# A change to a kernel

A Trainium2 kernel in raw Bass. Each change is traced through the code before it is run; then its result is given, and at the end why.

## The inputs

From the reference program:

~~~python
kernel_name = 'mk_early_fusion_d2_tok_img256_r4_1a2104'
~~~

The reference program's inputs, by name, type and shape:

~~~text
x: float32 [128, 1, 224, 224]
txt: float32 [128, 32, 64]
L0_tok_W: float32 [7, 64]
L0_tok_b: float32 [64]
L0_attn_ln_w: float32 [64]
L0_attn_ln_b: float32 [64]
L0_attn_Wu: float32 [64, 128]
L0_attn_bu: float32 [128]
L0_attn_Wv: float32 [64, 128]
L0_attn_bv: float32 [128]
L0_attn_Wbase: float32 [64, 128]
L0_attn_bbase: float32 [128]
L0_attn_q_w: float32 [1, 128]
L0_attn_q_b: float32 [1, 128]
L0_attn_k_w: float32 [1, 128]
L0_attn_k_b: float32 [1, 128]
L0_attn_w_rel: float32 [2047]
L0_attn_Wo: float32 [128, 64]
L0_attn_bo: float32 [64]
L0_ffn_hl_w: float32 [4, 16, 64]
L0_ffn_hl_b: float32 [4, 16]
L0_ffn_wq: float32 [4, 4, 16, 16]
L0_ffn_wk: float32 [4, 16, 16]
L0_ffn_wv: float32 [4, 16, 16]
L0_ffn_gate_w: float32 [4, 4, 64]
L0_ffn_gate_b: float32 [4, 4]
L0_ffn_ln_g: float32 [16]
L0_ffn_ln_b: float32 [16]
L0_ffn_fc1_w: float32 [16, 16]
L0_ffn_fc1_b: float32 [16]
L0_ffn_fc2_w: float32 [16, 16]
L0_ffn_fc2_b: float32 [16]
L0_ffn_fnorm_g: float32 [16]
L0_ffn_fnorm_b: float32 [16]
L0_ffn_fgate_w: float32 [4, 64]
L1_attn_Wk: float32 [64, 64]
L1_attn_Wv: float32 [64, 64]
L1_attn_Wr: float32 [64, 64]
L1_attn_Wo: float32 [64, 64]
L1_attn_Wk_ffn: float32 [64, 256]
L1_attn_Wv_ffn: float32 [256, 64]
L1_attn_Wr_ffn: float32 [64, 64]
L1_attn_g1: float32 [64]
L1_attn_b1: float32 [64]
L1_attn_g2: float32 [64]
L1_attn_b2: float32 [64]
L1_attn_spatial_decay: float32 [64]
L1_attn_spatial_first: float32 [64]
L1_ffn_Wr: float32 [64, 64]
L1_ffn_br: float32 [64]
L1_ffn_W1: float32 [64, 64, 128]
L1_ffn_b1: float32 [64, 128]
L1_ffn_W2: float32 [64, 128, 64]
L1_ffn_b2: float32 [64, 64]
~~~

## The kernel

This version passes the check below. Parts that the changes do not touch are left out, as marked.

~~~python
from contextlib import ExitStack
import numpy as np
import concourse.bass as bass
from concourse import mybir
F32 = mybir.dt.float32
BF16 = mybir.dt.bfloat16
U32 = mybir.dt.uint32
ALU = mybir.AluOpType
ACT = mybir.ActivationFunctionType
AX_X = mybir.AxisListType.X
ds = bass.ds
B, IMG, TXT, D = 128, 224, 32, 64
GRID = 8
NTOK = GRID * GRID + TXT
P = 128
G = 4
NG = B // G
GC = G * D
FC = (G // 2) * NTOK
# ... lines 20 to 22 left out
NX = 64
SLOT = 128
NBLK = 2 * B * NTOK // SLOT + NX
# ... lines 26 to 35 stand in the diff
    eng.wait_ge(sem, value)
def grouped(eng, n, *stages, unroll=2):
    lmax = max(lag for lag, _ in stages)
    lo = -(-(lmax + 2) // unroll) * unroll
    def step(t, first, last):
        for lag, stage in stages:
            if isinstance(t, int) and not first <= t - lag < last:
                continue
            stage(t - lag, (t - lag) % unroll)
    for t in range(lo):
        step(t, 0, n)
    with eng.Fori(lo // unroll, n // unroll) as turn:
        for u in range(unroll):
            for lag, stage in stages:
                stage(turn * unroll + (u - lag), (u - lag) % unroll)
    for t in range(n, n + lmax):
        step(t, 0, n)
class Link:
    def __init__(self, eng, sem, g, per, at=0):
        self.eng, self.sem, self.base, self.per, self.n = eng, sem, g * per + at, per - at, 0
    def __call__(self, ins):
        self.n += 1
        assert self.n <= self.per
        ins.then_inc(self.sem, 1)
        self.eng.wait_ge(self.sem, self.base + self.n)
def build(nc, t_in, out):
    ctx = ExitStack()
    with ctx:
        def sb(name, shape, dt=F32):
            return ctx.enter_context(nc.sbuf_tensor(name, shape, dt))
        def sem(name):
            return ctx.enter_context(nc.semaphore(name))
        class Arena:
            def __init__(self, tile):
                self.tile, self.at = tile, 0
            def __call__(self, name, shape):
                n = int(np.prod(shape[1:]))
                t = self.tile[0:shape[0], self.at:self.at + n]
                self.at += n
                assert self.at <= self.tile.shape[1], name
                dims = " ".join(f"d{i}" for i in range(len(shape) - 1))
                sizes = {f"d{i}": v for i, v in enumerate(shape[1:])}
                return t if len(shape) == 2 else t.rearrange(f"p ({dims}) -> p {dims}", **sizes)
        PS = ctx.enter_context(nc.psum_tensor("PS", [P, 8, 512], F32))
# ... lines 80 to 82 left out
        H = sb("H", [NTOK, B * D])
        XR = sb("XR", [P, B * D])
        ident = sb("ident", [P, P])
        loads, late_loads, zeroed = [], [], []
        def weight(name, shape, *parts):
            w = sb(name, shape)
            for where, src in parts:
                loads.append((w[where], src))
            return w
# ... lines 92 to 94 left out
        every = slice(None)
# ... lines 96 to 162 left out
        def spread(v, reps, n):
            return bass.AP(v.tensor, v.offset, [[0, reps], [1, n]])
# ... lines 165 to 177 left out
        c_g1, c_b1, c_g2, c_b2, c_w, c_u = (both("c_" + n, t_in["L1_attn_" + n]) for n in
                                            ("g1", "b1", "g2", "b2", "spatial_decay", "spatial_first"))
        c_start = tabs("c_start", [P, FC])
        c_decay = tabs("c_decay", [P, FC])
        d_wr = diagonal("d_wr", t_in["L1_ffn_Wr"])
# ... lines 183 to 192 stand in the diff
        t0, ta, tb, tc, td = (Arena(arena) for _ in range(5))
        ximg = t0("ximg", [RB, 2, G, 2, IMG])
        Y1 = XR[0:RB, :].rearrange("p (c r n) -> p c r n", c=2, r=4)
# ... lines 196 to 199 left out
        ones = sb("ones", [1, P])
        mhalf = sb("mhalf", [P, 16])
        stat = sb("stat", [P, 2, 3, 8])
        rstd = sb("rstd", [P, 2, 8])
        xc = sb("xc", [P, 2, GC])
        sq = sb("sq", [P, 2, GC])
        xn = sb("xn", [P, 2, GC])
        xF = sb("xF", [P, 2, FC])
# ... lines 208 to 272 left out
        w1 = tc("w1", [P, FC])
        w2 = tc("w2", [P, FC])
        w3 = tc("w3", [P, FC])
        w4 = tc("w4", [P, FC])
        sy = tc("sy", [P, FC])
# ... lines 278 to 308 stand in the diff
        img_in = [sem("img_in0"), sem("img_in1")]
        const_set, mask_set = sem("const_set"), sem("mask_set")
        rows_done, rows_kept = sem("rows_done"), sem("rows_kept")
        cols_done, cols_kept = sem("cols_done"), sem("cols_kept")
        wrep_done, gsel_done = sem("wrep_done"), sem("gsel_done")
        tok_done, tok_kept = sem("tok_done"), sem("tok_kept")
        tokT_done, tokT_kept = sem("tokT_done"), sem("tokT_kept")
        hank_done, rope_chain, rope_set = sem("hank_done"), sem("rope_chain"), sem("rope_set")
        ln_chain = sem("ln_chain")
        ln_var, ln_rstd, ln_xn = sem("ln_var"), sem("ln_rstd"), sem("ln_xn")
        ln_xT, ln_xF = sem("ln_xT"), sem("ln_xF")
        a_proj, a_silu = sem("a_proj"), sem("a_silu")
        a_rope, a_kpart, a_ropec = sem("a_rope"), sem("a_kpart"), sem("a_ropec")
        a_qk_done, a_kern, a_kernc = sem("a_qk_done"), sem("a_kern"), sem("a_kernc")
        a_av, a_uo, a_wo_done, a_h = sem("a_av"), sem("a_uo"), sem("a_wo_done"), sem("a_h")
        (b_sx, b_sxF, b_vs, b_vx, b_pad, b_k, b_kk, b_q, b_qk, b_s, b_max, b_sub, b_exp, b_pt, b_ptk, b_av, b_avk, b_bt, b_den, b_o, b_om, b_oT, b_oF, b_gate, b_gd, b_ge, b_gs, b_m1, b_pw1, b_r1, b_hn, b_fxT, b_fxF, b_fc1, b_h1, b_fc2, b_y, b_yT, b_pw2, b_r2, b_fo, b_foT, b_foF, b_fg, b_wd, b_we, b_h, b_chain4, b_chain5) = map(sem, (
            "b_sx b_sxF b_vs b_vx b_pad b_k b_kk b_q b_qk b_s b_max b_sub b_exp b_pt b_ptk b_av b_avk b_bt b_den b_o b_om b_oT b_oF b_gate b_gd b_ge b_gs b_m1 b_pw1 b_r1 b_hn b_fxT b_fxF b_fc1 b_h1 b_fc2 b_y b_yT b_pw2 b_r2 b_fo b_foT b_foF b_fg b_wd b_we b_h b_chain4 b_chain5").split())
        (c_kv, c_kvS, c_chain, c_arg, c_exp, c_sy, c_wod, c_x1, c_x2, c_var2, c_rstd2, c_xn2, c_xT2, c_h2F, c_ff, c_krS, c_kkS, c_r2S, c_vfd, c_fc, c_h, tab_set) = map(sem, (
# ... lines 327 to 334 stand in the diff
        block = ctx.enter_context(nc.Block())
        x_img = t_in["x"].rearrange("(g i) o (c p) w -> g p (i o c) w", i=G, c=2)
        def bank(i, parts, cols):
            return PS[0:parts, i, 0:cols]
        def hgroup(g):
            return H[:, ds(g * GC, GC)]
        def ln_sums(eng, g, u, k):
            c = ln_chain
            c0 = k * NG * 5 + g * 5
            v = hgroup(g).rearrange("p (b d) -> p b d", d=D)
            s = stat[0:NTOK, u, 0, 0:G]
            m = stat[0:NTOK, u, 1, 0:G]
            xcg, sqg = xc[0:NTOK, u, :], sq[0:NTOK, u, :]
            eng.tensor_reduce(s, v, AX_X, ALU.add).then_inc(c, 1)
            eng.wait_ge(c, c0 + 1)
            eng.tensor_scalar(m, s, -1.0 / D, None, ALU.mult).then_inc(c, 1)
            eng.wait_ge(c, c0 + 2)
            eng.tensor_tensor(xcg.rearrange("p (b d) -> p b d", d=D), v,
                              m.unsqueeze(2).broadcast_to([NTOK, G, D]), ALU.add).then_inc(c, 1)
            eng.wait_ge(c, c0 + 3)
            eng.tensor_tensor(sqg, xcg, xcg, ALU.mult).then_inc(c, 1)
            eng.wait_ge(c, c0 + 4)
            eng.tensor_reduce(s, sqg.rearrange("p (b d) -> p b d", d=D), AX_X, ALU.add).then_inc(c, 1)
            eng.wait_ge(c, c0 + 5)
        @block.sync
# ... lines 360 to 366 stand in the diff
                         t_in["txt"].rearrange("b t d -> t b d")).then_inc(txt_in, 16)
            def load_images(g, u):
                wait(sp, rows_done, g - 1)
# ... lines 370 to 393 stand in the diff
                             H[:, c * CH * D:(c + 1) * CH * D].rearrange("p (b d) -> p b d", d=D)).then_inc(out_sem, 16)
            sp.wait_ge(out_sem, 16 * (B // CH))
        @block.tensor
        def _(pe):
# ... lines 398 to 448 left out
            def a_project(g, u):
# ... lines 450 to 459 left out
                for q in range(2):
                    mm = pe.matmul(PS[0:NTOK, V_, q * 256:(q + 1) * 256], xF[:, u, q * NTOK:(q + 1) * NTOK],
                                   a_wv[:, :, :].rearrange("p k e -> p (k e)"), start=False, stop=True,
                                   skip_group_check=True)
# ... lines 464 to 494 left out
            def to_features(src, dst_bank, rows=NTOK):
                for q in range(2):
                    mm = pe.transpose(PS[:, dst_bank, q * NTOK:(q + 1) * NTOK], src[:, q * P:(q + 1) * P],
                                      ident[0:NTOK, 0:NTOK])
                return mm
# ... lines 500 to 655 left out
            def c_transpose2(g, u):
                pe.wait_ge(c_xn2, g + 1)
                wait(pe, c_h2F, g)
                to_features(xn2[:, u, :], T2).then_inc(c_xT2, 1)
# ... lines 660 to 680 left out
            grouped(pe, NG, (1, c_transpose), (3, c_transpose2), (1, c_kvr), (3, c_mix), (2, c_out), (3, c_values))
            pe.wait_ge(c_h, NG)
# ... lines 683 to 721 stand in the diff
                wait(pe, e_h, g - 1)
                for k in range(EB):
                    mm = pe.matmul(PS[:, 2 + u % 2, k * SLOT:(k + 1) * SLOT], wx[0:D + 1, u, k, 0:NHX],
                                   xT[:, u % 2, k * SLOT:(k + 1) * SLOT], start=True, stop=True)
                mm.then_inc(e_up, 1)
            def e_output(g, u):
# ... lines 728 to 736 stand in the diff
        def _(act):
            act.wait_ge(weights_in, 16 * len(loads))
# ... lines 739 to 754 left out
            for k in range(B // 8):
                act.wait_ge(tokT_done, k + 1)
                act.activation(H[0:64, k * 512:(k + 1) * 512], bank(k % 2, 64, 512), ACT.Identity).then_inc(tokT_kept, 1)
            T_, B_, S_, U_, V_ = range(5)
            def a_features(g, u):
                act.wait_ge(ln_xT, g + 1)
                wait(act, a_proj, (g - 1) * 4)
                act.activation(xF[:, u, :], bank(T_, P, FC), ACT.Identity, bias=a_lnb[:, :],
                               scale=a_lnw[:, :]).then_inc(ln_xF, 1)
            def a_silus(g, u):
                wait(act, a_rope, g - 1)
                wait(act, a_uo, g - 1)
                for k, (bk, dst, bias) in enumerate(((B_, Bs, a_bb), (S_, Bw, a_bs), (U_, U, a_bu))):
                    act.wait_ge(a_proj, g * 4 + k + 1)
                    act.activation(dst[:, u, :], bank(bk, P, G * NTOK), ACT.Silu, bias=bias[:, :]).then_inc(a_silu, 1)
# ... lines 770 to 774 left out
            def copy_out(dst, src, **kw):
                return act.activation(dst, src, ACT.Identity, **kw)
# ... lines 777 to 849 left out
            act.wait_ge(tab_set, 3)
            T_, A_, R_, OO, T2, K0, K1, ZZ = range(8)
            def c_features(g, u):
                act.wait_ge(ln_xT, 2 * NG + g + 1)
                wait(act, c_kv, g - 1)
                act.activation(xF[:, u, :], bank(T_, P, FC), ACT.Identity, bias=c_b1[:, :], scale=c_g1[:, :]).then_inc(ln_xF, 1)
# ... lines 856 to 870 left out
            def c_relu2(g, u):
# ... lines 872 to 875 left out
                act.activation(r2S[:, :], PS[0:NTOK, ZZ, 0:GC], ACT.Tanh, scale=0.5).then_inc(c_r2S, 1)
                act.wait_ge(c_krS, g + 1)
                act.activation(kk2[:, :, :], kr[:, :, :], ACT.Square).then_inc(c_kkS, 1)
            grouped(act, NG, (1, c_features), (3, c_features2), (1, c_kvs), (3, c_relu2), (2, c_exps))
            act.wait_ge(c_h, NG)
# ... lines 881 to 908 stand in the diff
            pool.memset(mhalf[:, :], -0.5).then_inc(const_set, 1)
            pool.memset(Vx[:, :, :, :].rearrange("p a b c -> p (a b c)"), 0.0).then_inc(const_set, 1)
# ... lines 911 to 919 left out
            def a_power(g, u):
                pool.wait_ge(ln_var, g + 1)
                wait(pool, ln_xn, g - 1)
                pool.tensor_tensor(rstd[0:NTOK, u, 0:G], stat[0:NTOK, u, 2, 0:G], mhalf[0:NTOK, 0:G],
                                   ALU.pow).then_inc(ln_rstd, 1)
            def a_kparts(g, u):
                pool.wait_ge(a_silu, g * 4 + 2)
                wait(pool, a_rope, g - 1)
                for dst, src, tab in ((ka, Bs, rk[0]), (kb, Bw, rk[1])):
                    pool.tensor_tensor(dst[:, u, :].rearrange("p (b t) -> p b t", b=G),
                                       src[:, u, :].rearrange("p (b t) -> p b t", b=G),
                                       tab[:, :].unsqueeze(1).broadcast_to([P, G, NTOK]), ALU.mult).then_inc(a_kpart, 1)
            grouped(pool, NG, (0, a_power), (1, a_kparts))
            pool.wait_ge(a_h, NG)
            def b_power(g, u):
                pool.wait_ge(ln_var, NG + g + 1)
                wait(pool, ln_xn, NG + g - 1)
                pool.tensor_tensor(rstd[0:NTOK, u, 0:G], stat[0:NTOK, u, 2, 0:G], mhalf[0:NTOK, 0:G],
                                   ALU.pow).then_inc(ln_rstd, 1)
# ... lines 939 to 947 left out
            def b_weigh(g, u):
                pool.wait_ge(b_gs, g + 1)
                wait(pool, b_pw1, g)
                pool.tensor_tensor(M1[:, :].rearrange("p (m d) -> p m d", d=DH),
                                   OT[:, u, :, :].rearrange("p b (m d) -> p (b m) d", d=DH),
                                   gs[:, :].unsqueeze(2).broadcast_to([NTOK, G * NM, DH]), ALU.mult).then_inc(b_m1, 1)
            def b_pow1(g, u):
                pool.wait_ge(b_pw1, g + 1)
                pool.tensor_tensor(hst[:, 3, :], hst[:, 2, :], mhalf[0:NTOK, :], ALU.pow).then_inc(b_r1, 1)
            def b_pow2(g, u):
                pool.wait_ge(b_pw2, g + 1)
                pool.tensor_tensor(hst[:, 3, :], hst[:, 2, :], mhalf[0:NTOK, :], ALU.pow).then_inc(b_r2, 1)
# ... lines 960 to 962 left out
            def c_power(g, u):
                pool.wait_ge(ln_var, 2 * NG + g + 1)
                wait(pool, ln_xn, 2 * NG + g - 1)
                pool.tensor_tensor(rstd[0:NTOK, u, :], stat[0:NTOK, u, 2, :], mhalf[0:NTOK, 0:2 * G],
                                   ALU.pow).then_inc(ln_rstd, 1)
            def c_power2(g, u):
                pool.wait_ge(c_var2, g + 1)
                wait(pool, c_xn2, g - 1)
                pool.tensor_tensor(hst2[:, u, G:2 * G], hst2[:, u, 0:G], mhalf[0:NTOK, 0:G], ALU.pow).then_inc(c_rstd2, 1)
            grouped(pool, NG, (0, c_power), (2, c_power2))
            pool.wait_ge(c_h, NG)
# ... lines 974 to 999 stand in the diff
            n = 0
            for (w, b_), (ws, bs_), (t0, t1, t2) in (((a_qk[0], a_qk[1]), (a_qks[0], a_qks[1]), rq),
# ... lines 1002 to 1019 left out
            dve.wait_ge(tokT_kept, B // 8)
            dve.wait_ge(txt_in, 16)
            K_, O_, W_ = 5, 6, 7
            def a_ln(g, u):
                wait(dve, ln_rstd, g - 1)
                ln_sums(dve, g, u, 0)
                dve.tensor_scalar(stat[0:NTOK, u, 2, 0:G], stat[0:NTOK, u, 0, 0:G], (1 + EPS5) / D,
                                  EPS5 * EPS5, ALU.mult, ALU.add).then_inc(ln_var, 1)
            def a_norm(g, u):
                dve.wait_ge(ln_rstd, g + 1)
                wait(dve, ln_xT, g - 1)
# ... lines 1031 to 1221 left out
            def rows_of(t):
                return t.rearrange("p (b d) -> p b d", d=D)
            def c_ln(g, u):
                wait(dve, ln_rstd, 2 * NG + g - 1)
                ln_sums(dve, g, u, 2)
                s_ = stat[0:NTOK, u, 0, 0:G]
# ... lines 1228 to 1249 left out
            def c_wkv2(g, u):
# ... lines 1251 to 1264 left out
                dve.tensor_tensor(sy[:, :], w3[:, :], w2[:, :], ALU.mult).then_inc(c_sy, 1)
            def c_resid(g, u):
# ... lines 1267 to 1272 left out
                s_, m_ = hst2[:, u, 0:G], hst2[:, u, G:2 * G]
# ... lines 1274 to 1280 left out
                dve.tensor_scalar(s_, s_, 1.0 / D, EPS5, ALU.mult, ALU.add).then_inc(c_var2, 1)
            def c_norm2(g, u):
                dve.wait_ge(c_rstd2, g + 1)
                wait(dve, c_xT2, g - 1)
                dve.tensor_tensor(rows_of(xn2[:, u, :]), rows_of(hc2[:, u, :]),
                                  hst2[:, u, G:2 * G].unsqueeze(2).broadcast_to([NTOK, G, D]), ALU.mult).then_inc(c_xn2, 1)
            def c_end(g, u):
                dve.wait_ge(c_vfd, g + 1)
                link = Link(dve, c_fc, g, 3)
                link(dve.scalar_tensor_tensor(fT2[:, :], r2S[:, :], 1.0, PS[0:NTOK, ZZ, GC:2 * GC], ALU.add, ALU.mult))
                link(dve.scalar_tensor_tensor(fT2[:, :], fT2[:, :], 0.5, X2[:, u, :], ALU.mult, ALU.add))
                link(dve.tensor_tensor(hgroup(g), hgroup(g), fT2[:, :], ALU.add))
# ... lines 1293 to 1374 stand in the diff
                link(dve.tensor_tensor(rows_of(Y2g[:, t]), rows_of(Y2g[:, t]), gate[1], ALU.mult))
                link(dve.tensor_tensor(XR[0:NTOK, t], XR[0:NTOK, t], Y2g[:, t], ALU.add))
                dve.tensor_tensor(H[:, t], H[:, t], XR[0:NTOK, t], ALU.add).then_inc(d_comb, 1)
# ... lines 1378 to 1382 left out
def _constants():
# ... lines 1384 to 1396 left out
        sel[m, r, c] = 1
    half = E_ATT // 2
    inv = (10000.0 ** (-np.arange(half, dtype=np.float32) / np.float32(half))).astype(np.float32)
# ... lines 1400 to 1405 stand in the diff
    }
def kernel(**inputs):
# ... lines 1408 to 1410 left out
    arrays, t_in = {}, {}
# ... lines 1412 to 1414 left out
              "t_fc2_w": ("L0_ffn_fc2_w", (1, 0), (DH, DH)), "t_gate_w": ("L0_ffn_gate_w", (0, 2, 1), (NH, NE * DH, NE))}
    for name, (source, axes, shape) in turned.items():
        inputs[name] = np.ascontiguousarray(np.transpose(inputs[source], axes)).reshape(shape)
# ... lines 1418 to 1425 stand in the diff
        arrays[f"in_{name}_dram"] = a
        t_in[name] = nc.dram_tensor(f"in_{name}_dram", a.shape, mybir.dt.from_np(a.dtype), kind="ExternalInput").ap()
    out = nc.dram_tensor("out_0_dram", (B, NTOK, D), F32, kind="ExternalOutput").ap()
# ... lines 1429 to 1431 left out
~~~

## The check

Each version is built for the chip and then run in the instruction-level simulator with its race detector on. The run must end, and the outputs must be finite and agree with the reference within bounds. A version can fail by a data race, a semaphore race, a deadlock, NaN or inf, wrong values, a read of memory that it has not written, or a refusal by the build. The simulator fills memory that was never written with NaN and refuses most reads of bytes that still belong to an earlier tile. The race detector takes semaphore waits and drains, with what follows from them, as order. Queue order serves between TensorE's matmuls and transposes, except in the row-tile case below; on another engine it does not order a compute instruction's write after an earlier compute instruction's read, whatever the distance. It also counts as data races, when nothing orders them, two engines on one PSUM bank and 32-partition quadrant, reads included; two matmuls from different row tiles of one tiling mode into one bank and quadrant; and two Pool instructions in which different Q7 cores both read or both write the same 16 partitions, the cores being counted from each operand's start partition. A wait on an engine's compute instruction covers its earlier compute instructions. Most reads of SBUF or PSUM bytes last written under another tensor's name are refused, padding included.

## Change 1, to the kernel above

~~~diff
--- before.py
+++ after.py
@@ -26,10 +26,15 @@
 NHX = 128
 EB = 4
 CH = B // 4
+GD = 8
+NR = B // GD
+GDC = GD * D
+ROW = D + 1
+TRASH = 2 * B * NTOK
 NU = G * NH
 E_ATT = 128
 EPS5, EPS8 = 1e-5, 1e-8
-C_LINKS, D_LINKS = 14, 12
+C_LINKS = 14
 def wait(eng, sem, value):
     if isinstance(value, int) and value <= 0:
         return
@@ -183,10 +188,12 @@
         d_br = weight("d_br", [1, G, NX],
                       *[((every, b, every), t_in["L1_ffn_br"].rearrange("(o e) -> o e", o=1)) for b in range(G)])
         d_tri = weight("d_tri", [NTOK, NTOK], ((every, every), t_in["c_tri"][0:NTOK, 0:NTOK]))
-        d_trix = weight("d_trix", [NX, NX], ((every, every), t_in["c_tri"][0:NX, 0:NX]))
-        d_iota = weight("d_iota", [NTOK, NBLK], ((every, every), spread(t_in["c_iota"], NTOK, NBLK)))
+        d_iota = weight("d_iota", [P, NX], ((every, every), spread(t_in["c_iota"], P, NX)))
+        d_step = weight("d_step", [P, 9], ((every, every), t_in["c_step"]))
+        d_tokf = weight("d_tokf", [NTOK, B * 2], ((every, every), t_in["c_tok"]))
+        d_tok = sb("d_tok", [NTOK, NR, GD, 2], U32)
         d_trib = sb("d_trib", [NTOK, NTOK], BF16)
-        d_oneb = sb("d_oneb", [NTOK, 1], BF16)
+        d_oneb = sb("d_oneb", [NTOK, P], BF16)
         onesq = sb("onesq", [P, P])
         cmask = tabs("cmask", [NTOK, NE, NTOK // 2]).bitcast(BF16)
         identb = tabs("identb", [NTOK, NTOK // 2]).bitcast(BF16)
@@ -278,31 +285,43 @@
         fT = tc("fT", [NTOK, GC])
         def bf(name, n):
             return td(name, [NTOK, n // 2]).bitcast(BF16)
-        OH1, OH2, OHs = (bf(n, B * NX) for n in ("OH1", "OH2", "OHs"))
-        OD = td("OD", [NTOK, B * NX])
-        Lg = sb("Lg", [NTOK, 2, G, NX])
-        m8 = sb("m8", [NTOK, 2, G, 8])
-        i8 = sb("i8", [NTOK, 2, G, 8], U32)
+        OH = [bf(f"OH{u}", 2 * GD * NX) for u in range(2)]
+        OHs = [bf(f"OHs{u}", GD * NX) for u in range(2)]
+        dxc = td("dxc", [NTOK, 2, GDC])
+        dsq = td("dsq", [NTOK, GDC])
+        dxn = td("dxn", [NTOK, 2, GDC])
+        dxF = td("dxF", [P, 2, 2 * FC])
+        dst = td("dst", [NTOK, 2, 4, GD])
+        Lg = td("Lg", [NTOK, 2, GD, NX])
+        m8 = td("m8", [NTOK, 2, GD, 8])
+        i8 = td("i8", [NTOK, 2, GD, 8]).bitcast(U32)
+        TI = td("TI", [NTOK, 2, 2, GD])
+        slx = td("slx", [NTOK, GDC])
+        slg = td("slg", [NTOK, GDC])
+        slp = td("slp", [NTOK, 2, GDC])
+        TS_ = td("TS_", [NTOK, 2 * GD])
+        cc, cap, off = (td(n, [P, 2, NX]) for n in ("cc", "cap", "off"))
+        fill, offn, dif, capx, ccx = (td(n, [P, NX]) for n in ("fill", "offn", "dif", "capx", "ccx"))
+        over = td("over", [P, NX, 7])
+        nb = td("nb", [P, 2, NX + 1])
+        tab1, tab2, tabx = (td(n, [P, 2, NX]) for n in ("tab1", "tab2", "tabx"))
+        bex = td("bex", [P, 2])
+        SLu = sb("SLu", [NTOK, 2, 2, GD], U32)
         TV = sb("TV", [NTOK, 2, B])
-        TI = sb("TI", [NTOK, 2, B])
-        TS_ = sb("TS_", [NTOK, 2, B])
-        SLu = sb("SLu", [NTOK, 2, B], U32)
-        cnt = sb("cnt", [NX, 3, B])
-        cs = sb("cs", [NX, 8])
-        cmp = sb("cmp", [NX, NBLK])
-        blk = sb("blk", [1, NBLK])
         blku = sb("blku", [1, NBLK], U32)
+        XG = Arena(XR)("XG", [NTOK, 2, GD, 2, ROW])
         te = Arena(arena)
-        xb = te("xb", [P, 4, EB, D])
-        wx = te("wx", [P, 4, EB, NHX + D])
+        xb = te("xb", [P, 4, EB, ROW])
+        wx = te("wx", [P, 4, EB, NHX + 2 * D])
         xT = te("xT", [D + 1, 2, EB * SLOT])
         hT = te("hT", [P, 2, EB * SLOT])
         yb = te("yb", [P, 2, EB, D])
         Y2g = te("Y2g", [NTOK, B * D])
-        zt = sb("zt", [P, 1024])
+        zt = sb("zt", [P, 16, ROW])
+        ztf = sb("ztf", [P, 16])
         wpack = t_in["t_experts"]
-        XD = nc.dram_tensor("routed_rows", (NBLK * SLOT, D), F32, kind="Internal").ap()
-        YD = nc.dram_tensor("expert_rows", (NBLK * SLOT, D), F32, kind="Internal").ap()
+        XD = nc.dram_tensor("routed_rows", (NBLK * SLOT, ROW), F32, kind="Internal").ap()
+        YD = nc.dram_tensor("expert_rows", (TRASH + P, D), F32, kind="Internal").ap()
         weights_in = sem("weights_in")
         late_in, zeros_set = sem("late_in"), sem("zeros_set")
         txt_in = sem("txt_in")
@@ -327,8 +346,9 @@
             "c_kv c_kvS c_chain c_arg c_exp c_sy c_wod c_x1 c_x2 c_var2 c_rstd2 c_xn2 c_xT2 c_h2F c_ff c_krS c_kkS c_r2S c_vfd c_fc c_h tab_set").split())
         c_tab = sem("c_tab")
         out_sem = sem("out_sem")
-        (d_xr, d_lg, d_lgS, d_m8, d_i8, d_top, d_chain, d_diff, d_exp, d_oh, d_cnt, d_nblk, d_base, d_off, d_rank, d_rankS, d_slots, d_cmp, d_blkp, d_blk, zeros_out, scat, e_ones, e_xT, e_xTs, e_up, e_h, e_down, e_y, e_go, d_go, d_sum, d_comb) = map(sem, (
-            "d_xr d_lg d_lgS d_m8 d_i8 d_top d_chain d_diff d_exp d_oh d_cnt d_nblk d_base d_off d_rank d_rankS d_slots d_cmp d_blkp d_blk zeros_out scat e_ones e_xT e_xTs e_up e_h e_down e_y e_go d_go d_sum d_comb").split())
+        (d_lg, d_lgS, d_m8, d_i8, d_top, d_ohs, d_rank, d_book, d_cell, d_slots, d_rows, d_tokc, d_exp, d_diff, d_fin, d_blkp, d_blk, zt_set, zeros_out, e_ones, e_xT, e_xTs, e_up, e_h, e_down, e_y, go, d_comb) = map(sem, (
+            "d_lg d_lgS d_m8 d_i8 d_top d_ohs d_rank d_book d_cell d_slots d_rows d_tokc d_exp d_diff d_fin d_blkp d_blk zt_set zeros_out e_ones e_xT e_xTs e_up e_h e_down e_y go d_comb").split())
+        scat = [sem(f"scat{u}") for u in range(2)]
         e_in = [sem(f"e_in{u}") for u in range(4)]
         e_st = [sem(f"e_st{u}") for u in range(2)]
         gath = [sem(f"gath{c}") for c in range(4)]
@@ -360,7 +380,7 @@
         def _(sp):
             for dst, src in loads:
                 sp.dma_start(dst, src).then_inc(weights_in, 16)
-            sp.wait_ge(zeros_set, len(zeroed) + 1)
+            sp.wait_ge(zeros_set, len(zeroed))
             for dst, src in late_loads:
                 sp.dma_start(dst, src).then_inc(late_in, 16)
             sp.dma_start(H[GRID * GRID:NTOK, :].rearrange("p (b d) -> p b d", d=D),
@@ -370,24 +390,28 @@
                 sp.dma_start(ximg[:, u, :, :, :].rearrange("p i c w -> p (i c) w"),
                              x_img[ds(g, 1)].rearrange("o p n w -> p (o n) w")).then_inc(img_in[u], 16)
             grouped(sp, NG, (0, load_images))
-            sp.wait_ge(zeros_set, len(zeroed) + 1)
-            xd = XD.rearrange("(n p r) d -> n p (r d)", p=P, r=1024 // D)
+            sp.wait_ge(zt_set, 3)
+            xd = XD.rearrange("(n p r) d -> n p (r d)", p=P, r=16)
             for n in range(xd.shape[0]):
-                sp.dma_start(xd[n], zt[:, :]).then_inc(zeros_out, 16)
+                sp.dma_start(xd[n], zt[:, :, :].rearrange("p r d -> p (r d)")).then_inc(zeros_out, 16)
             def load_blocks(g, u):
-                wait(sp, e_down, g - 3)
+                wait(sp, e_st[u % 2], (g - 2 - u % 2) * 32)
                 sp.dma_start(xb[:, u, :, :], XD[ds(g * (EB * SLOT), EB * SLOT)].rearrange("(k p) d -> p k d", p=P)
                              ).then_inc(e_in[u], 16)
                 for k in range(EB):
                     e = sp.value_load(blku[0:1, ds(g * EB + k, 1)], min_val=0, max_val=NX - 1)
                     sp.dma_start(wx[:, u, k, :], wpack[ds(e, 1)].rearrange("o p w -> p (o w)")).then_inc(e_in[u], 16)
-            def store_blocks(g, u):
-                sp.wait_ge(e_y, g + 1)
-                sp.dma_start(YD[ds(g * (EB * SLOT), EB * SLOT)].rearrange("(k p) d -> p k d", p=P),
-                             yb[:, u % 2, :, :]).then_inc(e_st[u % 2], 16)
-            sp.wait_ge(scat, 16 * 2 * B)
+            for u in range(2):
+                sp.wait_ge(scat[u], 16 * B)
             sp.wait_ge(d_blk, 1)
-            grouped(sp, NBLK // EB, (0, load_blocks), (3, store_blocks), unroll=4)
+            grouped(sp, NBLK // EB, (0, load_blocks), unroll=4)
+            for st in e_st:
+                sp.wait_ge(st, 16 * NBLK // 2)
+            yd = YD[0:TRASH, :].rearrange("(k t b) d -> k t (b d)", k=2, t=NTOK)
+            for c in range(B // CH):
+                for k, dst in enumerate((XR, Y2g)):
+                    sp.dma_start(dst[0:NTOK, c * CH * D:(c + 1) * CH * D],
+                                 yd[k, :, c * CH * D:(c + 1) * CH * D]).then_inc(gath[c], 16)
             for c in range(B // CH):
                 sp.wait_ge(d_comb, c + 1)
                 sp.dma_start(out[c * CH:(c + 1) * CH].rearrange("b t d -> t b d"),
@@ -683,39 +707,43 @@
             def d_transpose(g, u):
                 pe.wait_ge(ln_xn, 3 * NG + g + 1)
                 wait(pe, ln_xF, 3 * NG + g)
-                to_features(xn[0:NTOK, u, :], 0).then_inc(ln_xT, 1)
+                for q in range(4):
+                    mm = pe.transpose(PS[:, 0, q * NTOK:(q + 1) * NTOK], dxn[:, u, q * P:(q + 1) * P], ident[0:NTOK, 0:NTOK])
+                mm.then_inc(ln_xT, 1)
             def d_logits(g, u):
                 pe.wait_ge(ln_xF, 3 * NG + g + 1)
                 wait(pe, d_lgS, g)
-                pe.matmul(bank(1, NTOK, G * NX), ones[:, 0:NTOK], d_br[:, :, :].rearrange("p b e -> p (b e)"),
+                pe.matmul(bank(1, NTOK, GD * NX), ones[:, 0:NTOK],
+                          d_br[:, :, :].rearrange("p b e -> p (b e)").unsqueeze(1).broadcast_to([1, GD // G, G * NX]),
                           start=True, stop=True)
-                for q in range(2):
-                    mm = pe.matmul(PS[0:NTOK, 1, q * 2 * NX:(q + 1) * 2 * NX], xF[:, u, q * NTOK:(q + 1) * NTOK],
+                for q in range(4):
+                    mm = pe.matmul(PS[0:NTOK, 1, q * 2 * NX:(q + 1) * 2 * NX], dxF[:, u, q * NTOK:(q + 1) * NTOK],
                                    flat(d_wr), start=False, stop=True, skip_group_check=True)
                 mm.then_inc(d_lg, 1)
-            grouped(pe, NG, (1, d_transpose), (1, d_logits))
-            pe.wait_ge(d_oh, 3)
-            for b in range(B):
-                mm = pe.matmul(PS[0:NX, 2, b:b + 1], OHs[:, b * NX:(b + 1) * NX], d_oneb[:, :], start=True, stop=True)
-            mm.then_inc(d_cnt, 1)
-            pe.wait_ge(d_nblk, 1)
-            pe.matmul(PS[0:NX, 3, 0:1], d_trix[:, :], cs[:, 0:1], start=True, stop=True).then_inc(d_base, 1)
-            pe.wait_ge(d_cmp, 1)
-            pe.matmul(PS[0:1, 3, 0:NBLK], onesq[0:NX, 0:1], cmp[:, :], start=True, stop=True).then_inc(d_blkp, 1)
-            pe.wait_ge(d_off, 1)
             def d_ranks(g, u):
-                wait(pe, d_rankS, g - 1)
-                pe.matmul(bank(4 + u, NTOK, 512), onesq[0:NX, 0:NTOK], OD[0:NX, ds(g * 512, 512)], start=True, stop=False)
-                pe.matmul(bank(4 + u, NTOK, 512), d_trib[:, :], OHs[:, ds(g * 512, 512)], start=False,
-                          stop=True).then_inc(d_rank, 1)
-            grouped(pe, B // 8, (0, d_ranks))
+                pe.wait_ge(d_ohs, g + 1)
+                wait(pe, d_slots, g - 1)
+                pe.matmul(bank(2 + u, NTOK, GD * NX), d_trib[:, :], OHs[u][:, :], start=True, stop=True)
+                for b in range(1, GD):
+                    pe.matmul(PS[0:NTOK, 2 + u, b * NX:GD * NX], d_oneb[:, 0:NTOK], OHs[u][:, 0:(GD - b) * NX],
+                              start=False, stop=True, skip_group_check=True)
+                for b in range(GD):
+                    mm = pe.matmul(bank(4 + u, P, NX), d_oneb[:, :], OHs[u][:, b * NX:(b + 1) * NX],
+                                   start=(b == 0), stop=(b == GD - 1))
+                mm.then_inc(d_rank, 1)
+            pe.wait_ge(tab_set, 5)
+            grouped(pe, NR, (1, d_transpose), (1, d_logits), (1, d_ranks))
+            pe.wait_ge(d_fin, 1)
+            for h in range(2):
+                mm = pe.matmul(PS[0:1, 6, h * P:(h + 1) * P], bex[:, h:h + 1], ident[:, :], start=True, stop=True)
+            mm.then_inc(d_blkp, 1)
             pe.wait_ge(e_ones, 2)
             def e_transpose(g, u):
                 pe.wait_ge(e_in[u], (g - u) * (4 * (1 + EB)) + 16 * (1 + EB))
                 wait(pe, e_xTs, g - 1)
-                pe.sem_inc(e_go, 1)
+                pe.sem_inc(go, 1)
                 for k in range(EB):
-                    mm = pe.transpose(PS[0:D, u % 2, k * SLOT:(k + 1) * SLOT], xb[:, u, k, :], ident[:, :])
+                    mm = pe.transpose(PS[0:D, u % 2, k * SLOT:(k + 1) * SLOT], xb[:, u, k, 0:D], ident[:, :])
                 mm.then_inc(e_xT, 1)
             def e_hidden(g, u):
                 pe.wait_ge(e_xTs, g + 1)
@@ -728,9 +756,8 @@
                 pe.wait_ge(e_h, g + 1)
                 wait(pe, e_y, g - 1)
                 for k in range(EB):
-                    o = PS[:, 4 + u % 2, k * D:(k + 1) * D]
-                    pe.matmul(o, hT[:, u % 2, k * SLOT:(k + 1) * SLOT], wx[:, u, k, NHX:NHX + D], start=True, stop=False)
-                    mm = pe.matmul(o, onesq[96:97, :], wx[96:97, u, k, 0:D], start=False, stop=True)
+                    mm = pe.matmul(PS[:, 4 + u % 2, k * D:(k + 1) * D], hT[:, u % 2, k * SLOT:(k + 1) * SLOT],
+                                   wx[:, u, k, NHX:NHX + D], start=True, stop=True)
                 mm.then_inc(e_down, 1)
             grouped(pe, NBLK // EB, (0, e_transpose), (2, e_output), (1, e_hidden), unroll=4)
         @block.scalar
@@ -881,28 +908,32 @@
             def d_features(g, u):
                 act.wait_ge(ln_xT, 3 * NG + g + 1)
                 wait(act, d_lg, g - 1)
-                copy_out(xF[:, u, :], bank(0, P, FC)).then_inc(ln_xF, 1)
+                copy_out(dxF[:, u, :], bank(0, P, 2 * FC)).then_inc(ln_xF, 1)
+            def d_keep(g, u):
+                act.wait_ge(ln_xn, 3 * NG + g + 1)
+                wait(act, scat[u], (g - u) * (8 * 2 * GD))
+                copy_out(XG[:, u, :, :, 0:D], dxn[:, u, :].rearrange("p (b d) -> p b d", d=D).unsqueeze(2)
+                         .broadcast_to([NTOK, GD, 2, D])).then_inc(d_rows, 1)
             def d_logitsS(g, u):
                 act.wait_ge(d_lg, g + 1)
-                wait(act, d_i8, (g - 1) * G)
-                copy_out(Lg[:, u, :, :], bank(1, NTOK, G * NX).rearrange("p (b e) -> p b e", b=G)).then_inc(d_lgS, 1)
-            grouped(act, NG, (1, d_features), (1, d_logitsS))
+                wait(act, d_i8, (g - 1) * GD)
+                copy_out(Lg[:, u, :, :], bank(1, NTOK, GD * NX).rearrange("p (b e) -> p b e", b=GD)).then_inc(d_lgS, 1)
+            grouped(act, NR, (1, d_features), (1, d_logitsS), (1, d_keep))
             act.wait_ge(d_diff, 1)
             act.activation(TV[:, 1, :], TV[:, 1, :], ACT.Exp).then_inc(d_exp, 1)
             def e_rows(g, u):
                 act.wait_ge(e_xT, g + 1)
                 wait(act, e_up, g - 1)
                 copy_out(xT[0:D, u % 2, :], bank(u % 2, D, EB * SLOT)).then_inc(e_xTs, 1)
-            def e_out(g, u):
-                act.wait_ge(e_down, g + 1)
-                wait(act, e_st[u % 2], (g - u % 2) * 8)
-                copy_out(yb[:, u % 2, :, :], bank(4 + u % 2, P, EB * D).rearrange("p (k d) -> p k d", k=EB)).then_inc(e_y, 1)
-            grouped(act, NBLK // EB, (0, e_rows), (2, e_out), unroll=4)
+            grouped(act, NBLK // EB, (0, e_rows), unroll=4)
         @block.gpsimd
         def _(pool):
             for tile in zeroed:
                 pool.memset(tile[:], 0.0).then_inc(zeros_set, 1)
-            pool.memset(zt[:, :], 0.0).then_inc(zeros_set, 1)
+            pool.memset(zt[:, :, :].rearrange("p r d -> p (r d)"), 0.0).then_inc(zt_set, 1)
+            pool.memset(ztf[:, :], float(TRASH)).then_inc(zt_set, 1)
+            pool.wait_ge(zt_set, 2)
+            pool.tensor_copy(zt.bitcast(U32)[:, :, D], ztf[:, :]).then_inc(zt_set, 1)
             pool.memset(onesq[:, :], 1.0).then_inc(const_set, 1)
             pool.memset(d_oneb[:, :], 1.0).then_inc(const_set, 1)
             pool.memset(ones[:, :], 1.0).then_inc(const_set, 1)
@@ -974,26 +1005,30 @@
             def d_power(g, u):
                 pool.wait_ge(ln_var, 3 * NG + g + 1)
                 wait(pool, ln_xn, 3 * NG + g - 1)
-                pool.tensor_tensor(rstd[0:NTOK, u, 0:G], stat[0:NTOK, u, 2, 0:G], mhalf[0:NTOK, 0:G],
-                                   ALU.pow).then_inc(ln_rstd, 1)
-            def d_keep(g, u):
-                pool.wait_ge(ln_xn, 3 * NG + g + 1)
-                pool.tensor_copy(XR[0:NTOK, ds(g * GC, GC)], xn[0:NTOK, u, :]).then_inc(d_xr, 1)
-            grouped(pool, NG, (0, d_power), (1, d_keep))
-            pool.wait_ge(zeros_out, 16 * (NBLK * SLOT * D // (P * 1024)))
-            pool.wait_ge(d_slots, 1)
-            pool.wait_ge(d_xr, NG)
-            for b in range(B):
-                for k in range(2):
-                    pool.indirect_dma_start(XD, bass.IndirectOffsetOnAxis(SLu[:, k, b:b + 1], 0),
-                                            XR[0:NTOK, b * D:(b + 1) * D], None).then_inc(scat, 16)
-            pool.wait_ge(scat, 16 * 2 * B)
-            for st in e_st:
-                pool.wait_ge(st, 16 * (NBLK // EB // 2))
-            for b in range(B):
-                for k, dst in enumerate((XR, Y2g)):
-                    pool.indirect_dma_start(dst[0:NTOK, b * D:(b + 1) * D], None, YD,
-                                            bass.IndirectOffsetOnAxis(SLu[:, k, b:b + 1], 0)).then_inc(gath[b // CH], 16)
+                pool.tensor_tensor(dst[:, u, 3, :], dst[:, u, 2, :], mhalf[0:NTOK, 0:GD], ALU.pow).then_inc(ln_rstd, 1)
+            def d_label(g, u):
+                wait(pool, scat[u], (g - u) * (8 * 2 * GD))
+                pool.tensor_copy(XG.bitcast(U32)[:, u, :, :, D], d_tok[:, ds(g, 1), :, :].rearrange("p o b k -> p (o b) k")).then_inc(d_tokc, 1)
+            def d_scatter(g, u):
+                pool.wait_ge(d_slots, g + 1)
+                pool.wait_ge(d_rows, g + 1)
+                pool.wait_ge(d_tokc, g + 1)
+                pool.sem_inc(go, 1)
+                for b in range(GD):
+                    for k in range(2):
+                        pool.indirect_dma_start(XD, bass.IndirectOffsetOnAxis(SLu[:, u, k, b:b + 1], 0),
+                                                XG[:, u, b, k, :], None).then_inc(scat[u], 16)
+            pool.wait_ge(zeros_out, 16 * (NBLK // 16))
+            pool.wait_ge(tab_set, 4)
+            grouped(pool, NR, (0, d_power), (1, d_label), (2, d_scatter))
+            def e_back(g, u):
+                pool.wait_ge(e_y, g + 1)
+                pool.sem_inc(go, 1)
+                for k in range(EB):
+                    pool.indirect_dma_start(YD, bass.IndirectOffsetOnAxis(xb.bitcast(U32)[:, u, k, D:D + 1], 0),
+                                            yb[:, u % 2, k, :], None, bounds_check=TRASH - 1,
+                                            oob_is_err=False).then_inc(e_st[u % 2], 16)
+            grouped(pool, NBLK // EB, (2, e_back), unroll=4)
         @block.vector
         def _(dve):
             dve.wait_ge(weights_in, 16 * len(loads))
@@ -1293,82 +1328,116 @@
                 dve.sem_inc(c_h, 1)
             grouped(dve, NG, (2, c_wkv1), (0, c_ln), (2, c_wkv2), (3, c_end), (2, c_resid), (0, c_norm), (2, c_norm2))
             dve.wait_ge(c_h, NG)
-            def d_ln(g, u):
+            link = Link(dve, tab_set, 0, 5, 3)
+            link(dve.tensor_copy(d_tok[:, :, :, :].rearrange("p r b k -> p (r b k)"), d_tokf[:, :]))
+            link(dve.tensor_copy(d_trib[:, :], d_tri[:, :]))
+            link = Link(dve, c_tab, 0, 10, 5)
+            for t in (cc, cap, off, tabx):
+                link(dve.memset(t[:, :, :].rearrange("p a e -> p (a e)"), 0.0))
+            link(dve.memset(nb[:, :, :].rearrange("p a e -> p (a e)"), 0.0))
+            def sums_of(t):
+                return t.rearrange("p (b d) -> p b d", d=D)
+            def d_sums(g, u):
                 wait(dve, ln_rstd, 3 * NG + g - 1)
-                ln_sums(dve, g, u, 3)
-                dve.tensor_scalar(stat[0:NTOK, u, 2, 0:G], stat[0:NTOK, u, 0, 0:G], 1.0 / D, EPS5,
-                                  ALU.mult, ALU.add).then_inc(ln_var, 1)
+                link = Link(dve, ln_chain, g, 5)
+                link.base += 3 * NG * 5
+                v, s_, m_ = sums_of(H[:, ds(g * GDC, GDC)]), dst[:, u, 0, :], dst[:, u, 1, :]
+                link(dve.tensor_reduce(s_, v, AX_X, ALU.add))
+                link(dve.tensor_scalar(m_, s_, -1.0 / D, None, ALU.mult))
+                link(dve.tensor_tensor(sums_of(dxc[:, u, :]), v, m_.unsqueeze(2).broadcast_to([NTOK, GD, D]), ALU.add))
+                link(dve.tensor_tensor(dsq[:, :], dxc[:, u, :], dxc[:, u, :], ALU.mult))
+                link(dve.tensor_reduce(s_, sums_of(dsq[:, :]), AX_X, ALU.add))
+                dve.tensor_scalar(dst[:, u, 2, :], s_, 1.0 / D, EPS5, ALU.mult, ALU.add).then_inc(ln_var, 1)
             def d_norm(g, u):
                 dve.wait_ge(ln_rstd, 3 * NG + g + 1)
                 wait(dve, ln_xT, 3 * NG + g - 1)
-                wait(dve, d_xr, g - 1)
-                dve.tensor_tensor(rows_of(xn[0:NTOK, u, :]), rows_of(xc[0:NTOK, u, :]),
-                                  rstd[0:NTOK, u, 0:G].unsqueeze(2).broadcast_to([NTOK, G, D]), ALU.mult).then_inc(ln_xn, 1)
+                wait(dve, d_rows, g - 1)
+                dve.tensor_tensor(sums_of(dxn[:, u, :]), sums_of(dxc[:, u, :]),
+                                  dst[:, u, 3, :].unsqueeze(2).broadcast_to([NTOK, GD, D]), ALU.mult).then_inc(ln_xn, 1)
             def d_best(g, u):
                 dve.wait_ge(d_lgS, g + 1)
-                dve.sem_inc(d_go, 1)
-                for b in range(G):
+                dve.sem_inc(go, 1)
+                for b in range(GD):
                     dve.max(out=m8[:, u, b, :], in_=Lg[:, u, b, :]).then_inc(d_m8, 1)
-                dve.wait_ge(d_m8, g * G + G)
-                dve.sem_inc(d_go, 1)
-                for b in range(G):
+                dve.wait_ge(d_m8, g * GD + GD)
+                dve.sem_inc(go, 1)
+                for b in range(GD):
                     dve.max_index(out=i8[:, u, b, :], in_max=m8[:, u, b, :], in_values=Lg[:, u, b, :]).then_inc(d_i8, 1)
-                dve.tensor_copy(TV[:, :, ds(g * G, G)], m8[:, u, :, 0:2].rearrange("p b k -> p k b")).then_inc(d_top, 1)
-                dve.wait_ge(d_i8, g * G + G)
-                dve.tensor_copy(TI[:, :, ds(g * G, G)], i8[:, u, :, 0:2].rearrange("p b k -> p k b")).then_inc(d_top, 1)
-            grouped(dve, NG, (2, d_best), (0, d_ln), (0, d_norm))
-            dve.wait_ge(d_top, 2 * NG)
-            dve.tensor_copy(d_trib[:, :], d_tri[:, :]).then_inc(d_oh, 1)
+                dve.tensor_copy(TV[:, :, ds(g * GD, GD)], m8[:, u, :, 0:2].rearrange("p b k -> p k b"))
+                dve.wait_ge(d_i8, g * GD + GD)
+                dve.tensor_copy(TI[:, u, :, :], i8[:, u, :, 0:2].rearrange("p b k -> p k b")).then_inc(d_top, 1)
+                dve.wait_ge(d_top, g * 2 + 1)
+                wait(dve, d_rank, g - 1)
+                dve.tensor_tensor(OH[u][:, :].rearrange("p (m e) -> p m e", e=NX),
+                                  TI[:, u, :, :].rearrange("p k b -> p (k b)").unsqueeze(2).broadcast_to([NTOK, 2 * GD, NX]),
+                                  d_iota[0:NTOK, :].unsqueeze(1).broadcast_to([NTOK, 2 * GD, NX]), ALU.is_equal).then_inc(d_top, 1)
+                dve.wait_ge(d_top, g * 2 + 2)
+                dve.tensor_tensor(OHs[u][:, :], OH[u][:, 0:GD * NX], OH[u][:, GD * NX:2 * GD * NX], ALU.add).then_inc(d_ohs, 1)
+            def d_places(g, u):
+                n = 1 - u
+                dve.wait_ge(d_rank, g + 1)
+                dve.tensor_tensor(capx[:, :], cap[:, u, :], off[:, u, :], ALU.add)
+                dve.tensor_tensor(ccx[:, :], cc[:, u, :], off[:, u, :], ALU.add)
+                link = Link(dve, d_book, g, 12)
+                link(dve.tensor_tensor(cc[:, n, :], cc[:, u, :], bank(4 + u, P, NX), ALU.add))
+                link(dve.tensor_tensor(fill[:, :], cc[:, n, :], cap[:, u, :], ALU.subtract))
+                link(dve.tensor_tensor(over[:, :, :], fill[:, :].unsqueeze(2).broadcast_to([P, NX, 7]),
+                                       d_step[:, 2:9].unsqueeze(1).broadcast_to([P, NX, 7]), ALU.is_gt))
+                link(dve.tensor_copy(nb[:, 0, 0:1], nb[:, 1, NX:NX + 1]))
+                link(dve.tensor_reduce(nb[:, 0, 1:NX + 1], over[:, :, :], AX_X, ALU.add))
+                link(dve.tensor_tensor_scan(nb[:, 1, :], onesq[:, 0:NX + 1], nb[:, 0, :], 0.0, ALU.mult, ALU.add))
+                dve.scalar_tensor_tensor(cap[:, n, :], nb[:, 0, 1:NX + 1], float(SLOT), cap[:, u, :], ALU.mult, ALU.add)
+                link(dve.scalar_tensor_tensor(offn[:, :], nb[:, 1, 0:NX], float(SLOT), cap[:, u, :], ALU.mult, ALU.subtract))
+                link(dve.tensor_tensor(dif[:, :], offn[:, :], off[:, u, :], ALU.subtract))
+                x, y = slx[:, :].rearrange("p (b e) -> p b e", e=NX), slg[:, :].rearrange("p (b e) -> p b e", e=NX)
+                def each(t):
+                    return t[0:NTOK, :].unsqueeze(1).broadcast_to([NTOK, GD, NX])
+                link(dve.tensor_tensor(x, bank(2 + u, NTOK, GD * NX).rearrange("p (b e) -> p b e", e=NX), each(ccx), ALU.add))
+                link(dve.tensor_tensor(y, x, each(capx), ALU.is_ge))
+                link(dve.tensor_tensor(y, y, each(dif), ALU.mult))
+                link(dve.tensor_tensor(x, x, y, ALU.add))
+                dve.tensor_tensor(slp[:, :, :], slx[:, :].unsqueeze(1).broadcast_to([NTOK, 2, GDC]),
+                                  OH[u][:, :].rearrange("p (k m) -> p k m", k=2), ALU.mult).then_inc(d_cell, 1)
+                dve.scalar_tensor_tensor(fill[:, :], nb[:, 0, 1:NX + 1], 0.0, dif[:, :], ALU.is_gt, ALU.mult)
+                j = d_step[:, 0:2].unsqueeze(2).broadcast_to([P, 2, NX])
+                dve.tensor_tensor(tab1[:, :, :], nb[:, 1, 0:NX].unsqueeze(1).broadcast_to([P, 2, NX]), j, ALU.is_le)
+                dve.tensor_tensor(tab2[:, :, :], nb[:, 1, 1:NX + 1].unsqueeze(1).broadcast_to([P, 2, NX]), j, ALU.is_le).then_inc(d_cell, 1)
+                dve.wait_ge(d_cell, g * 4 + 2)
+                dve.tensor_reduce(TS_[:, :], slp[:, :, :].rearrange("p k (b e) -> p (k b) e", e=NX), AX_X, ALU.add)
+                dve.tensor_tensor(off[:, n, :], off[:, u, :], fill[:, :], ALU.add)
+                dve.tensor_tensor(tab1[:, :, :], tab1[:, :, :], tab2[:, :, :], ALU.subtract).then_inc(d_cell, 1)
+                dve.wait_ge(d_cell, g * 4 + 3)
+                wait(dve, scat[u], (g - u) * (8 * 2 * GD))
+                dve.tensor_copy(SLu[:, u, :, :].rearrange("p k b -> p (k b)"), TS_[:, :]).then_inc(d_slots, 1)
+                dve.tensor_tensor(tabx[:, :, :], tabx[:, :, :], tab1[:, :, :], ALU.add).then_inc(d_cell, 1)
+                dve.wait_ge(d_cell, g * 4 + 4)
+            grouped(dve, NR, (1, d_norm), (2, d_places), (0, d_sums), (1, d_best))
             dve.tensor_tensor(TV[:, 1, :], TV[:, 1, :], TV[:, 0, :], ALU.subtract).then_inc(d_diff, 1)
-            def seq(t):
-                return t.rearrange("p (b e) -> p b e", e=NX)
-            iota = d_iota[:, 0:NX].unsqueeze(1).broadcast_to([NTOK, B, NX])
-            link = Link(dve, d_chain, 0, D_LINKS)
-            for k, oh in enumerate((OH1, OH2)):
-                link(dve.tensor_tensor(seq(oh[:, :]), TI[:, k, :].unsqueeze(2).broadcast_to([NTOK, B, NX]), iota, ALU.is_equal))
-            dve.tensor_tensor(OHs[:, :], OH1[:, :], OH2[:, :], ALU.add).then_inc(d_oh, 2)
+            link = Link(dve, d_top, 0, 2 * NR + 4, 2 * NR)
+            link(dve.tensor_tensor(tab1[:, :, :], tabx[:, :, :], d_iota[:, :].unsqueeze(1).broadcast_to([P, 2, NX]), ALU.mult))
+            dve.tensor_reduce(bex[:, :], tab1[:, :, :], AX_X, ALU.add).then_inc(d_fin, 1)
             dve.wait_ge(d_exp, 1)
             link(dve.tensor_scalar(TV[:, 0, :], TV[:, 1, :], 1.0, None, ALU.add))
             link(dve.reciprocal(TV[:, 0, :], TV[:, 0, :]))
             link(dve.tensor_tensor(TV[:, 1, :], TV[:, 1, :], TV[:, 0, :], ALU.mult))
-            dve.wait_ge(d_cnt, 1)
-            link(dve.tensor_tensor_scan(cnt[:, 0, :], onesq[0:NX, 0:B], PS[0:NX, 2, 0:B], 0.0, ALU.mult, ALU.add))
-            link(dve.tensor_tensor(cnt[:, 1, :], cnt[:, 0, :], PS[0:NX, 2, 0:B], ALU.subtract))
-            link(dve.tensor_scalar(cmp[:, :], d_iota[0:NX, :], float(SLOT), cnt[:, 0, B - 1:B], ALU.mult, ALU.is_lt))
-            dve.tensor_reduce(cs[:, 0:1], cmp[:, :], AX_X, ALU.add).then_inc(d_nblk, 1)
-            dve.wait_ge(d_base, 1)
-            link(dve.tensor_scalar(cs[:, 2:3], PS[0:NX, 3, 0:1], float(SLOT), None, ALU.mult))
-            link(dve.tensor_tensor(cs[:, 3:4], PS[0:NX, 3, 0:1], cs[:, 0:1], ALU.add))
-            dve.tensor_scalar(cmp[:, :], d_iota[0:NX, :], cs[:, 3:4], None, ALU.is_ge).then_inc(d_cmp, 1)
-            link(dve.tensor_scalar(cnt[:, 2, :], cnt[:, 1, :], cs[:, 2:3], None, ALU.add))
-            dve.tensor_tensor(seq(OD[0:NX, :]), cnt[:, 2, :].unsqueeze(2).broadcast_to([NX, B, NX]),
-                              ident[0:NX, 0:NX].unsqueeze(1).broadcast_to([NX, B, NX]), ALU.mult).then_inc(d_off, 1)
             dve.wait_ge(d_blkp, 1)
-            link(dve.tensor_scalar(blk[:, :], PS[0:1, 3, 0:NBLK], float(NX - 1), None, ALU.min))
-            dve.tensor_copy(blku[:, :], blk[:, :]).then_inc(d_blk, 1)
-            def d_slot(g, u):
-                dve.wait_ge(d_rank, g + 1)
-                link = Link(dve, d_chain, g, 4)
-                link.base = D_LINKS + g * 4
-                for k, oh in enumerate((OH1, OH2)):
-                    pr = (xc, sq)[k][0:NTOK, :, :].rearrange("p a b -> p (a b)")
-                    ins = dve.tensor_tensor(pr, bank(4 + u, NTOK, 512), oh[:, ds(g * 512, 512)], ALU.mult)
-                    link(ins)
-                    ins = dve.tensor_reduce(TS_[:, k, ds(g * 8, 8)], seq(pr), AX_X, ALU.add)
-                    link(ins)
-                dve.sem_inc(d_rankS, 1)
-            grouped(dve, B // 8, (0, d_slot))
-            dve.tensor_copy(SLu[:, :, :], TS_[:, :, :]).then_inc(d_slots, 1)
+            dve.tensor_copy(blku[:, :], PS[0:1, 6, 0:NBLK]).then_inc(d_blk, 1)
+            dve.wait_ge(d_rows, NR)
             dve.memset(xT[D:D + 1, 0, :], 1.0).then_inc(e_ones, 1)
             dve.memset(xT[D:D + 1, 1, :], 1.0).then_inc(e_ones, 1)
             def e_relu(g, u):
                 dve.wait_ge(e_up, g + 1)
                 wait(dve, e_down, g - 1)
                 dve.tensor_scalar(hT[:, u % 2, :], bank(2 + u % 2, P, EB * SLOT), 0.0, None, ALU.max).then_inc(e_h, 1)
-            grouped(dve, NBLK // EB, (1, e_relu), unroll=4)
-            link = Link(dve, d_sum, 0, 2 * (B // CH))
+            def e_out(g, u):
+                dve.wait_ge(e_down, g + 1)
+                wait(dve, e_st[u % 2], (g - u % 2) * 32)
+                dve.tensor_tensor(yb[:, u % 2, :, :], PS[:, 4 + u % 2, 0:EB * D].rearrange("p (k d) -> p k d", k=EB),
+                                  wx[:, u, :, NHX + D:NHX + 2 * D], ALU.add).then_inc(e_y, 1)
+            grouped(dve, NBLK // EB, (1, e_relu), (2, e_out), unroll=4)
+            link = Link(dve, c_tab, 0, 10 + 2 * (B // CH), 10)
             for c in range(B // CH):
-                dve.wait_ge(gath[c], 16 * 2 * CH)
+                dve.wait_ge(gath[c], 16 * 2)
                 t = slice(c * CH * D, (c + 1) * CH * D)
                 gate = [TV[:, k, c * CH:(c + 1) * CH].unsqueeze(2).broadcast_to([NTOK, CH, D]) for k in range(2)]
                 dve.tensor_tensor(rows_of(XR[0:NTOK, t]), rows_of(XR[0:NTOK, t]), gate[0], ALU.mult)
@@ -1400,6 +1469,8 @@
     ang = np.arange(NTOK, dtype=np.float32)[None, :] * inv[:, None]
     return {
         "c_tri": np.triu(np.ones((P, P)), 1), "c_iota": np.arange(NBLK),
+        "c_step": np.concatenate([np.arange(NBLK).reshape(2, P).T, np.tile(SLOT * np.arange(7), (P, 1))], axis=1),
+        "c_tok": (np.arange(NTOK)[:, None, None] * B + np.arange(B)[None, :, None] + B * NTOK * np.arange(2)).reshape(NTOK, 2 * B),
         "c_ident": np.eye(P), "c_antid": np.eye(NTOK)[::-1], "c_filt": filt.T, "c_sel": sel.reshape(7, P),
         "c_jmask": (np.arange(P)[:, None] % GRID == np.arange(GRID)[None, :]),
         "c_cos": np.concatenate([np.cos(ang)] * 2), "c_sin": np.concatenate([-np.sin(ang), np.sin(ang)]),
@@ -1418,8 +1489,8 @@
     for source in {v[0] for v in turned.values()}:
         del inputs[source]
     w1, b1, w2, b2 = (inputs.pop("L1_ffn_" + n) for n in ("W1", "b1", "W2", "b2"))
-    pack = np.zeros((NX, P, NHX + D), np.float32)
-    pack[:, 0:D, 0:NHX], pack[:, D, 0:NHX], pack[:, 96, 0:D], pack[:, :, NHX:] = w1, b1, b2, w2
+    pack = np.zeros((NX, P, NHX + 2 * D), np.float32)
+    pack[:, 0:D, 0:NHX], pack[:, D, 0:NHX], pack[:, :, NHX:NHX + D], pack[:, :, NHX + D:] = w1, b1, w2, b2[:, None, :]
     inputs["t_experts"] = pack
     for name, a in list(inputs.items()) + [(k, np.ascontiguousarray(v, dtype=np.float32)) for k, v in _constants().items()]:
         a = np.ascontiguousarray(a)
~~~

### Trace

1. Inventory, in diff order.
- Constants GD=8, NR=16, GDC=512, ROW=65, TRASH=24576; D_LINKS goes. NBLK stays 256.
- Weights: d_iota [128,64], d_step [128,9], d_tokf [96,256], d_tok U32, d_oneb widened to [96,128]; d_trix goes.
- Arena `td` is rebuilt (OH, dxn, slp, cc, cap, off, nb, tab*). XG is a view of XR. xb becomes 65 wide and wx 256 wide. XD holds 65-word rows; YD is indexed by token.
- Semaphores: `go` replaces e_go and d_go, scat splits in two, zt_set is new.
- Sync: zero fill, loads, plain gathers. PE: 8-image groups, ranks in banks 2+u, counts in 4+u, block table in bank 6.
- ACT: d_keep. Pool: d_label, d_scatter, e_back. DVE: the running slot allocator, and e_out with the bias.
- Constants c_step and c_tok, and a new pack.

2. Space. Old `td` held 3·4096+8192 = 20480 words, so the arena is at least that wide. New `td` is about 10 thousand words. `te` is 1040+4096+1024+1024+512+8192 = 15888. Both fit. The separate tiles shrink on balance (Lg, cnt, cmp, blk, TI, TS_ leave). XG needs 2080 of XR's 8192 words.

3. Zero fill. XD has 32768 rows; `p=P, r=16` gives 16 DMAs, 256 increments, and Pool waits `16 * (NBLK // 16)` = 256. Is column D of zt overwritten in order? `pool.wait_ge(zt_set, 2)` stands between the memsets and the copy, and sync waits for 3. Every unused row therefore carries label 24576.

4. Sems reused. `Link(dve, tab_set, 0, 5, 3)` has base 3 and two links, giving 4 and 5; Pool waits 4 for d_tok and PE waits 5 for d_trib. The c_tab link starts at 5; its earlier increments are left out. It makes five links, then eight from 10, matching two per c. The d_top link starts at 32 = 2·NR and makes four links. ln_chain starts at 480 with five per group. `go` is incremented by three engines, yet no wait names it, so no wait can be met by a mixture.

5. Norm stages, DVE order `d_norm(t-1), d_places(t-2), d_sums(t), d_best(t-1)`. d_sums(2) rewrites dst[0,0]; ln_rstd ≥ 3·NG+1 means Pool has done group 0, hence ln_var of group 0. dxc is overwritten only after a link wait, which covers all earlier DVE work. d_norm(2) overwrites dxn[0]: ln_xT ≥ 3·NG+1 and d_rows ≥ 1 clear PE's and ACT's reads of group 0.

6. Top-two. Lg[u] is rewritten after d_i8 ≥ (g-1)·8, so group g-2 is read. OHs[u] is rewritten after d_rank ≥ g-1, so PE has read g-2. TV's copy has no increment, but the later d_top waits on DVE cover it.

7. Ranks. d_trib counts earlier tokens in an image; the seven `d_oneb` matmuls add image j into image j+b for all j. The first matmul starts the whole 512-column bank and the rest accumulate. Counts go to another bank, 4+u, as one open group. PE's `wait(pe, d_slots, g - 1)` means d_places(g-2) has finished reading both banks.

8. Allocator arithmetic. Links in d_places: cc, fill, over, nb copy, nb reduce, scan, offn, dif, x, y, y, x = 12, equal to the per count. For g=0 an expert with 200 rows has fill 200, exceeds 0 and 128, and gets 2 blocks; the scan gives its first block s, offn = 128s, slot = idx+128s. In a later group, idx below cap keeps `off`; idx at or above cap receives `dif`. fill is at most 768, so seven thresholds suffice. Total blocks cannot exceed 256. All values are exact in fp32.

9. Unlinked writes there: is cap[n] read too soon? offn reads cap[u], not cap[n], and its link wait covers the write. fill, tab1 and tab2 are covered by `d_cell, g * 4 + 2`; off[n] and tab1 by +3 and +4. The next d_places begins after that last wait.

10. scat. Each group adds 16·16 = 256 on scat[u]; `(g - u) * 128` is the total through g-2. Group g cannot scatter before d_rows, d_tokc and d_slots of g, each behind that wait, so increments of two groups do not mix. Sync's final 2048 = 8·256.

11. Deadlock in routing? d_places(g) at DVE step g+2 waits scatter(g-2), which Pool issues at step g after d_power(g); that needs d_sums(g), DVE step g, already past. d_norm(g) needs d_power(g), behind scatter(g-3), which needs d_places(g-3) at step g-1. PE's d_ranks(g) needs d_best(g), same step, after d_logits(g). No cycle.

12. Block table. tabx marks start ≤ j < end; bex sums expert ids; two matmuls turn its columns into a 256-wide row in bank 6. Neither accumulates into the other. Unused blocks yield expert 0.

13. Arena handover. xb and wx overwrite OH through Lg. Sync waits both scat totals and d_blk; d_blk follows DVE's reads and PE's read of bex. The xT memset follows DVE's own waits and d_rows.

14. Expert loop. load(g) waits e_st ≥ 32·(g-2-p): g=4 waits 64, all of e_back(0); g=63 waits 1920 = 30 groups of 64. Could e_back(g-2) fill the count early? It waits e_y, and e_out(g-2) waited for 32·(g-2-p), which is e_back(g-4) complete. This also frees wx, since e_back follows e_out. e_in steps 80 per round, 20·(g-u). Transpose(g+2) on PE needs e_back(g-2), which needs output(g-2), issued two steps earlier: no cycle.

15. Bias. e_out adds PSUM bank 4+p and wx columns 192:256, one PSUM input; the pack replicates b2 over partitions. xb columns 0:D alone reach PE.

16. Return. Labels are t·128+b+12288·k, and yd is `(k t b)`, consistent. Every one of 24576 rows is written once; label 24576 exceeds TRASH-1 and is dropped. Sync waits 2048 on each e_st, then gath gets 32, matching `16 * 2`. Scatters share a tensor but write distinct rows.

17. Legality. Offsets are U32 [P,1] columns; XG's copy has three free dims. Remaining doubt: `zt.bitcast` on a tensor, the broadcast moving operand against a flat output, and left-out bodies that might rebind `dst`. No printed line makes these fail.

18. Weighing: no fault was found. The riskiest new access is reusing xb and wx slots under scattered completions; `wait(dve, e_st[u % 2], (g - u % 2) * 32)` keeps the counts apart and closes it. The forecast is a pass, with residual doubt over the builder's acceptance.

Verdict before the run: it passes the check (chance of passing: 77 in 100).

### Result

The version passed the check.

## Why change 1 passed

A near version failed with a data race:

~~~text
RaceCondition: Single-core race (core 0)
WRITE(expert_rows) without proper synchronization with prior op WRITE(expert_rows) that updates e_st0 to 16, but this WRITE only waited on e_st0 >= 0. Both are SDMA packets (numbered per (queue, engine) ring, over the whole run, in the order their producers registered them): prior is packets on SWDGE queue 0 (qPoolDynamic) engines 14,15 (#256 on engine 0); current is packets on SWDGE queue 0 (qPoolDynamic) engines 1,2,3,4,5,6,7,8,9,10,11,12,13,14,15 (#260 on engine 0): the two DMAs spray these bytes over their engines differently (or the simulator does not know which engine moves which byte of [cut]
[cut]
~~~

From that version to this one:

~~~diff
--- before.py
+++ after.py
@@ -1027,5 +1027,6 @@
                 for k in range(EB):
                     pool.indirect_dma_start(YD, bass.IndirectOffsetOnAxis(xb.bitcast(U32)[:, u, k, D:D + 1], 0),
-                                            yb[:, u % 2, k, :], None).then_inc(e_st[u % 2], 16)
+                                            yb[:, u % 2, k, :], None, bounds_check=TRASH - 1,
+                                            oob_is_err=False).then_inc(e_st[u % 2], 16)
             grouped(pool, NBLK // EB, (2, e_back), unroll=4)
         @block.vector
~~~

The easiest place to break was the return scatter's padding. XD has `NBLK * SLOT` = 32768 rows and only 24576 carry tokens. The other 8192 keep the label `float(TRASH)` = 24576 from the zero fill. Without a bound, all of them land on one row of YD, which the near version left in range.

The near version's message reports exactly that kind of fault: two WRITEs of `expert_rows` with no wait between them. The prior one brings e_st0 to 16, so it is the first DMA of `e_back(0)`. The other is likely the first of `e_back(1)`: 256 scatters come before, each e_back issues four, and the packets are #256 and #260. That match assumes one packet per DMA on engine 0.

In this version `bounds_check=TRASH - 1` with `oob_is_err=False` drops label 24576. The remaining labels, `t·128 + b + 12288·k`, are distinct, so the e_back DMAs share no row and their writes need no order among themselves. The rule comes from the message; the Trainium skill's page on DMA agrees that nothing orders DMAs across the 16 engines and that the completion semaphore is the order available.

The final gather reads only `YD[0:TRASH, :]`, so the colliding row held no result. A chip run of the near version is not run.

The trace in hindsight. The forecast was right. Step 16 decided it: each of the 24576 rows is written once and label 24576 is dropped. It did not spell out that the drop prevents a write-write race among 8192 padding rows, and step 18 named the reuse of xb and wx as the riskiest access instead. The result settles step 17's doubts about `zt.bitcast`, the broadcast moving operand and a possible rebinding of `dst`, as far as the check goes. It also shows that the e_st waits complete although rows are dropped. Step 4 rested on left-out lines for the earlier c_tab increments.

To carry over. When a scatter takes its row numbers from a padded table, follow the padding's label to its destination: if several unordered DMAs would write that row, check that a bound drops it.
